# A change to a kernel

A Trainium2 kernel in Tile for eight cores. Each change is traced through the code before it is run; then its result is given, and at the end why.

## The inputs

From the reference program:

~~~python
kernel_name = 'mk_adaln_ffn_d1_seqx_r2_54912a'
_drawn_inputs = setup_float32
def setup_float32(seed: int=0):
    np.random.seed(seed)
    _w = jnp.asarray
    def _rec_inputs():
        import jax
        import jax.numpy as jnp
        _rk = jax.random.key(0)
        x = -7.109e-05 + 0.9999 * jax.random.normal(jax.random.fold_in(_rk, 1), (8, 512, 512), jnp.float32)
        _lenS = 512 - jax.random.randint(jax.random.fold_in(_rk, 7), (8,), 0, max(1, 512 // 4) + 1, jnp.int32)
        _lenS2 = 512 - jax.random.randint(jax.random.fold_in(_rk, 8), (8,), 0, max(1, 512 // 4) + 1, jnp.int32)
        cond_512 = 0.0061147 + 1.02565 * jax.random.normal(jax.random.fold_in(_rk, 11), (8, 256), jnp.float32)
        return (x, cond_512)
    x, cond_512 = _rec_inputs()
    def _L0_cond_setup():
        import jax, jax.numpy as jnp
        import numpy as np
        W_DIM = 256
        CLAMP = 256.0
        key = jax.random.key(0)
        ks = jax.random.split(key, 6)
        B, L, C = (8, 4096, 512)
        return {'x': jax.random.normal(ks[0], (B, L, C), dtype=jnp.float32), 'w': jax.random.normal(ks[1], (B, W_DIM), dtype=jnp.float32), 'weight': jax.random.normal(ks[2], (C, C), dtype=jnp.float32), 'bias': jax.random.normal(ks[3], (C,), dtype=jnp.float32), 'affine_w': jax.random.normal(ks[4], (C, W_DIM), dtype=jnp.float32), 'affine_b': jnp.ones((C,), dtype=jnp.float32)}
    _L0_cond_all = _L0_cond_setup()
    _L0_cond_in = {k: v for k, v in _L0_cond_all.items() if k in ('weight', 'bias', 'affine_w', 'affine_b')}
    del _L0_cond_all
    def _L0_ffn_setup():
        import jax, jax.numpy as jnp
        import numpy as np
        from math import ceil
        CAPACITY_FACTOR = 2.0
        MIN_CAPACITY = 4
        key = jax.random.key(0)
        ks = jax.random.split(key, 4)
        B, S, D, Di, E = (4, 1024, 512, 2048, 8)
        x = jax.random.normal(ks[0], (B, S, D), dtype=jnp.float32)
        Wr = jax.random.normal(ks[1], (D, E), dtype=jnp.float32) * D ** (-0.5)
        W1 = jax.random.normal(ks[2], (E, D, Di), dtype=jnp.float32) * D ** (-0.5)
        b1 = jnp.zeros((E, Di), dtype=jnp.float32)
        W2 = jax.random.normal(ks[3], (E, Di, D), dtype=jnp.float32) * Di ** (-0.5)
        b2 = jnp.zeros((E, D), dtype=jnp.float32)
        return {'x': x, 'Wr': Wr, 'W1': W1, 'b1': b1, 'W2': W2, 'b2': b2}
    _L0_ffn_all = _L0_ffn_setup()
    _L0_ffn_in = {k: v for k, v in _L0_ffn_all.items() if k in ('Wr', 'W1', 'b1', 'W2', 'b2')}
    del _L0_ffn_all
    return {'x': x, 'cond_512': cond_512, 'L0_cond_weight': _L0_cond_in['weight'], 'L0_cond_bias': _L0_cond_in['bias'], 'L0_cond_affine_w': _L0_cond_in['affine_w'], 'L0_cond_affine_b': _L0_cond_in['affine_b'], 'L0_ffn_Wr': _L0_ffn_in['Wr'], 'L0_ffn_W1': _L0_ffn_in['W1'], 'L0_ffn_b1': _L0_ffn_in['b1'], 'L0_ffn_W2': _L0_ffn_in['W2'], 'L0_ffn_b2': _L0_ffn_in['b2']}
def setup_float32(seed=0):
    import zlib
    import numpy as np
    out = dict(_drawn_inputs(seed))
    spreads = {'L0_cond_affine_b': (1.0, 0.2), 'L0_ffn_b1': (0.0, 0.272), 'L0_ffn_b2': (0.0, 0.1)}
    factors = {}
    for name, (base, spread) in spreads.items():
        noise = np.random.default_rng([zlib.crc32(name.encode()), seed]).standard_normal(out[name].shape)
        drawn = base * np.exp(spread * noise) if base else spread * noise
        out[name] = jnp.asarray(drawn.astype(out[name].dtype))
    for name, factor in factors.items():
        out[name] = (out[name] * factor).astype(out[name].dtype)
    return out
def setup_inputs():
    return {k: jnp.asarray(v).astype(jnp.bfloat16) for k, v in setup_float32(0).items()}
~~~

## The kernel

This version passes the check below. Parts that the changes do not touch are left out, as marked.

~~~python
import numpy as np
from concourse import mybir
import concourse.bass as bass
from concourse.libnrt import PhysicalAddress, get_dma_mask_from_physical, logical_to_physical_core_id
RG = [list(range(8))]
BF = mybir.dt.bfloat16
F16 = mybir.dt.float16
F32 = mybir.dt.float32
I16 = mybir.dt.int16
U32 = mybir.dt.uint32
ALU = mybir.AluOpType
ACT = mybir.ActivationFunctionType
AX = mybir.AxisListType
AXES = ("core_a", "core_b", "hbm")
PIECES = ((0, 256), (256, 128), (384, 128))
ROUNDS = 5
BITS = 4
def input_shard_spec():
    return {
        "x": (AXES, None, None),
        "cond_512": (AXES, None),
        "L0_ffn_W1": (AXES, None, None),
        "L0_ffn_b1": (AXES, None),
        "L0_ffn_W2": (AXES, None, None),
        "L0_ffn_b2": (AXES, None),
    }
def _pack(cols):
    out, off, o = [], {}, 0
    for n, a in cols.items():
        off[n] = (o, a.shape[1])
        o += a.shape[1]
        out.append(a)
    return np.concatenate(out, 1), off
def _consts():
    p = np.arange(128)
    f = {}
    f["ident"] = np.eye(128)
    f["rk"] = np.stack([(p % 16 + 1) * 2.0 ** (-BITS * (i + 1)) for i in range(ROUNDS)], 1)
    b = {}
    b["ident"] = np.eye(128)
    h = {}
    h["tri"] = (p[:, None] < p[None, :]) - 8192.0 * np.eye(128)
    h["ones"] = np.ones((128, 128))
    r = np.zeros((128, 16))
    r[p, p % 16] = 1.0
    h["r16"] = r
    fi = np.arange(32)
    h["row"] = p[:, None] * 4 + (fi % 4)[None, :] + 512 * (fi // 4)[None, :] - 2048
    jc = np.tile(np.repeat(np.arange(8) * 128 - 8192, 32), (128, 1))
    return _pack(f), _pack(b), _pack(h), jc.astype(np.int16)
def rows_to_owners(cc, sems, dense, rcv):
    n = 4 // len(rcv)
    rows = dense[:].rearrange("(s p t) d -> s p t d", s=8, p=128)
    for q, r in enumerate(rcv):
        inc = cc.remote_dma_broadcast_einops(
            r.rearrange("p s t d -> p s (t d)"),
            rows[:, :, q * n : (q + 1) * n, :].rearrange("s p t d -> s p (t d)"),
            remote_sem=sems[q], rearrange="R S p f -> S p R f",
        )
        cc.wait_inc(sems[q], inc, acquire=[r])
def to_rank0(tc, cc, sems, sent, fin, oall, order):
    for arm in tc.SwitchCoreId([mybir.EngineType.Pool]):
        rank = arm.logical % 8
        chip = [logical_to_physical_core_id(arm.logical - rank + r, arm.node_id_4, trn_type="TRN2") for r in range(8)]
        reach = [get_dma_mask_from_physical(src, chip[0]) for src in chip]
        masks = [sum(1 << e for e in [e for e in range(16) if m >> e & 1][:8]) for m in reach]
        pa = PhysicalAddress.from_phys(chip[0])
        for q in order:
            cc.remote_dma(
                oall[q][:, rank], fin[:, 2 * q : 2 * q + 2, :], remote_sem=sems[q], pid=pa.pnc, routing_id=pa.rid,
                dma_engine_mask=masks[rank], local_sem=sent,
            )
        cc.wait_inc(sent, 2 * bin(masks[rank]).count("1"), acquire_for_writing=[fin[:]])
        if rank == 0:
            for q in order:
                cc.wait_inc(sems[q], sum(bin(m).count("1") for m in masks), acquire=[oall[q][:]])
def kernel(tc, ins, outs):
    import ml_dtypes
    nc = tc.nc
    out = outs[0]
    (cf_np, cf_off), (cb_np, cb_off), (ch_np, ch_off), jc_np = _consts()
    cf_d = nc.inline_tensor(cf_np.astype(np.float32), name="constf")
    cb_d = nc.inline_tensor(cb_np.astype(ml_dtypes.bfloat16), name="constb")
    ch_d = nc.inline_tensor(ch_np.astype(np.float16), name="consth")
    jc_d = nc.inline_tensor(jc_np, name="constj")
    with (
        tc.sbuf_pool(name="sb", bufs=1) as sb,
        tc.tile_pool(name="dr", bufs=1, space=bass.MemoryType.DRAM) as dr,
    ):
        frctx = tc.tile_pool(name="fr", bufs=1)
        fr = frctx.__enter__()
# ... lines 92 to 100 stand in the diff
        ch = fr.tile([128, ch_np.shape[1]], F16, name="ch")
        cf = fr.tile([128, cf_np.shape[1]], F32, name="cf")
        jc = fr.tile([128, 256], I16, name="jc")
        bcol = sb.tile([128, 4], BF, name="bcol")
        wr = sb.tile([128, 4, 8], BF, name="wr")
        w1 = sb.tile([128, 4, 2048], BF, name="w1", tag="w1rcv")
        w2 = sb.tile([128, 16, 512], BF, name="w2")
        b1 = sb.tile([128, 16], BF, name="b1")
        b2 = sb.tile([128, 512], BF, name="b2")
        def CB(n):
            o, w = cb_off[n]
            return cb[:, o : o + w]
        def CH(n):
            o, w = ch_off[n]
            return ch[:, o : o + w]
# ... lines 116 to 274 stand in the diff
                sown[:], sc[:], remote_sem=cc.sems[0], rearrange="R p S t -> S p R t"
            )
            cc.wait_inc(cc.sems[0], inc, acquire=[sown[:]])
            inc = cc.remote_dma_broadcast_einops(
                yall[:].rearrange("(r p t) d -> r p (t d)", r=8, p=128), yr[:].rearrange("p t d -> p (t d)"),
                remote_sem=cc.sems[1], repeat="R p f -> S R p f",
            )
            cc.wait_inc(cc.sems[1], inc, acquire=[yall[:]])
# ... lines 283 to 292 stand in the diff
            src = so[:, 2 * th_ : 2 * th_ + 2].unsqueeze(3).to_broadcast([128, 2, 8, 16])
            if th_ == 0:
                nc.vector.tensor_copy(out=srp[:], in_=src)
            else:
                nc.scalar.copy(out=srp[:], in_=src)
# ... lines 298 to 304 stand in the diff
        lork = RK[:, 1:2]
        for i in range(ROUNDS):
            cnt = sb.tile([128, 1], F16, name="cnt", tag="cnt", bufs=2)
            jk = fr.tile([128, 512], BF, name="jk")
            nc.vector.tensor_scalar(
                out=jk[:], in0=prf, scalar1=th, scalar2=0.0, op0=ALU.is_ge, op1=ALU.add, accum_out=cnt[:]
            )
            if i > 0:
                lo2 = sb.tile([128, 1], F32, name=f"lo{i}")
                if lo is None:
                    nc.vector.tensor_scalar(out=lo2[:], in0=n[:], scalar1=step, scalar2=None, op0=ALU.mult)
                else:
                    nc.vector.tensor_scalar(out=lo2[:], in0=n[:], scalar1=step, scalar2=lo, op0=ALU.mult, op1=ALU.add)
                lo = lo2[:]
                lk = sb.tile([128, 1], F32, name=f"lk{i}")
                nxt = RK[:, i + 1 : i + 2] if i < ROUNDS - 1 else 2.0 ** (-BITS * ROUNDS)
                nc.vector.tensor_scalar(out=lk[:], in0=lo, scalar1=nxt, scalar2=None, op0=ALU.add)
                lork = lk[:]
            pc = ps.tile([128, 16], F32, name="pc", tag="sm")
            nc.tensor.matmul(pc[:], cnt[:].to_broadcast([128, 128]), CH("r16"), start=True, stop=True)
            warm_pe(3, pw)
            n = sb.tile([128, 1], F32, name=f"n{i}")
            jn = fr.tile([128, 16], F32, name="jn")
            nc.vector.tensor_scalar(
                out=jn[:], in0=pc[:], scalar1=1023.5, scalar2=0.0, op0=ALU.is_ge, op1=ALU.add, accum_out=n[:]
            )
            step = 2.0 ** (-BITS * (i + 1))
            th2 = sb.tile([128, 1], F32, name=f"th{i}")
            nc.vector.tensor_scalar(out=th2[:], in0=n[:], scalar1=step, scalar2=lork, op0=ALU.mult, op1=ALU.add)
            th = th2[:]
        lo2 = sb.tile([128, 1], F32, name="lo_last")
        nc.vector.tensor_scalar(out=lo2[:], in0=n[:], scalar1=step, scalar2=lo, op0=ALU.mult, op1=ALU.add)
        lo = lo2[:]
        mk = fr.tile([128, 64], F16, name="mk")
        nc.vector.tensor_scalar(out=mk[:, 0:32], in0=sv, scalar1=th, scalar2=None, op0=ALU.is_ge)
        nc.vector.scalar_tensor_tensor(
            out=mk[:, 32:64], in0=sv, scalar=lo, in1=mk[:, 0:32], op0=ALU.is_ge, op1=ALU.subtract
        )
        ptot = ps.tile([128, 64], F32, name="ptot", tag="sm")
        ptri = ps.tile([128, 64], F32, name="ptri", tag="sm")
        nc.tensor.matmul(ptot[:], CH("ones"), mk[:], start=True, stop=True)
        nc.tensor.matmul(ptri[:], CH("tri"), mk[:], start=True, stop=True)
        warm_pe(5, pw)
        scn = fr.tile([128, 65], F32, name="scn")
        nc.vector.memset(scn[:, 0:1], 0.0)
        nc.vector.tensor_tensor_scan(
            out=scn[:, 1:65], data0=ptot[:], data1=mk[:], initial=0.0, op0=ALU.add, op1=ALU.bypass
        )
        pos = fr.tile([128, 64], F32, name="pos")
        nc.vector.tensor_tensor(out=pos[:], in0=ptri[:], in1=scn[:, 0:64], op=ALU.add)
        posi = fr.tile([128, 32], I16, name="posi")
        nc.vector.tensor_tensor(out=posi[:], in0=pos[:, 0:32], in1=pos[:, 32:64], op=ALU.min)
        plo = fr.tile([128, 32], I16, name="plo")
        phi = fr.tile([128, 32], I16, name="phi")
        nc.vector.tensor_scalar(out=plo[:], in0=posi[:], scalar1=127, scalar2=None, op0=ALU.bitwise_and)
        nc.vector.tensor_scalar(out=phi[:], in0=posi[:], scalar1=-128, scalar2=None, op0=ALU.bitwise_and)
        ob = fr.tile([128, 8, 32], F16, name="ob")
        obr = fr.tile([128, 8, 32], F16, name="obr")
        oa = fr.tile([128, 128, 32], F16, name="oa")
        pi = ps.tile([128, 8], F32, name="pi", tag="sm")
        def lo_onehot(f0, f1):
            nc.vector.tensor_tensor(
                out=oa[:, :, f0:f1], in0=iot[:, :, f0:f1],
                in1=plo[:, f0:f1].unsqueeze(1).to_broadcast([128, 128, f1 - f0]), op=ALU.is_equal,
            )
        nc.vector.tensor_tensor(
            out=ob[:], in0=jc[:].rearrange("p (j f) -> p j f", f=32),
            in1=phi[:].unsqueeze(1).to_broadcast([128, 8, 32]), op=ALU.is_equal,
        )
        for f0 in range(0, 32, 8):
            lo_onehot(f0, f0 + 8)
            if f0 == 0:
                nc.vector.tensor_tensor(
                    out=obr[:], in0=ob[:], in1=CH("row").unsqueeze(1).to_broadcast([128, 8, 32]), op=ALU.mult
# ... lines 379 to 386 stand in the diff
        man0.__exit__(None, None, None)
        psctx.__exit__(None, None, None)
        frctx.__exit__(None, None, None)
        with (
            tc.tile_pool(name="ps2", bufs=2, space=bass.MemoryType.PSUM, reuse_waits="tile") as ps,
            tc.tile_pool(name="lt", bufs=1, reuse_waits="tile") as lt,
        ):
            man = tc.manual_schedule(
                engines={mybir.EngineType.Pool, mybir.EngineType.PE, mybir.EngineType.DVE}
            )
            man.__enter__()
            ysT = sb.tile([128, 4, 1024], BF, name="ysT")
            hT = lt.tile([128, 16, 1024], BF, name="hT")
            ysels = []
            for j in range(8):
                ysel = sb.tile([128, 512], BF, name=f"ysel{j}")
                ysels.append(ysel)
                nc.gpsimd.indirect_dma_start(
                    out=ysel[:], out_offset=None, in_=yall[:, :],
                    in_offset=bass.IndirectOffsetOnAxis(ap=idx[:, j : j + 1], axis=0),
                )
            G = sb.tile([128, 8], F32, name="G")
            for j in range(8):
                nc.gpsimd.indirect_dma_start(
                    out=G[:, j : j + 1], out_offset=None, in_=stab[:, :],
                    in_offset=bass.IndirectOffsetOnAxis(ap=idx[:, j : j + 1], axis=0),
                )
            b1f = sb.tile([128, 16], F32, name="b1f")
            nc.vector.tensor_copy(out=b1f[:], in_=b1[:])
            def rows_t(j):
                pt = ps.tile([128, 512], BF, name="pt2", tag="tp2")
                for d in range(4):
                    nc.tensor.transpose(
                        pt[:, d * 128 : (d + 1) * 128], ysels[j][:, d * 128 : (d + 1) * 128], CB("ident")
                    )
                nc.vector.tensor_copy(
                    out=ysT[:, :, j * 128 : (j + 1) * 128], in_=pt[:].rearrange("p (d s) -> p d s", d=4)
                )
            def ffn1(s0, sn, m):
                ph = ps.tile([128, 512], F32, name="ph", tag="mm2", bufs=6)
                for d in range(4):
                    nc.tensor.matmul(
                        ph[:, 0:sn], w1[:, d, m * 128 : (m + 1) * 128], ysT[:, d, s0 : s0 + sn],
                        start=(d == 0), stop=(d == 3),
                    )
                nc.scalar.activation(
                    out=hT[:, m, s0 : s0 + sn], in_=ph[:, 0:sn], func=ACT.Gelu, bias=b1f[:, m : m + 1]
                )
            rows_t(0)
            for m in range(16):
                ffn1(0, 128, m)
                if m in (2, 6, 10):
                    rows_t({2: 1, 6: 2, 10: 3}[m])
            for m in range(16):
                ffn1(128, 384, m)
                if m < 4:
                    rows_t(4 + m)
            nc.gpsimd.tensor_copy(out=w2[:, 0, 0:1], in_=ysels[7][:, 0:1])
            nc.sync.dma_start(out=w2[:], in_=ins["L0_ffn_W2"][0].rearrange("(t p) c -> p t c", p=128))
            zero = sb.tile([128, 512], BF, name="zero")
            nc.gpsimd.tensor_copy(out=zero[:, 0:1], in_=ysels[7][:, 0:1])
            nc.gpsimd.memset(zero[:], 0.0)
            dense = [dr.tile([4096, n], BF, name=f"dense{i}") for i, (_, n) in enumerate(PIECES)]
            for i, (_, n) in enumerate(PIECES):
                nc.sync.dma_start(
                    out=dense[i][:].rearrange("(p a b) d -> p a (b d)", p=128, b=512 // n),
                    in_=zero[:].unsqueeze(1).to_broadcast([128, 32 * n // 512, 512]),
                )
            oall = [[lt.tile([128, 8, 2, 256], BF, name=f"oall{h}_{q}") for q in range(2)] for h in range(2)]
            for o in oall[0] + oall[1]:
                nc.gpsimd.memset(o[:], 0.0)
            for m in range(16):
                ffn1(512, 512, m)
            gb2 = lt.tile([128, 8, 512], BF, name="gb2")
            for j in range(8):
                nc.vector.tensor_scalar(out=gb2[:, j, :], in0=b2[:], scalar1=G[:, j : j + 1], scalar2=None, op0=ALU.mult)
            rcv0 = sb.tile([128, 2, 8, 2, 256], BF, name="rcv0", tag="w1rcv")
            rcv = [
                [rcv0[:, q] for q in range(2)],
                [lt.tile([128, 8, 4, 128], BF, name="rcv1")],
# ... lines 467 to 470 left out
            def ffn2(i, j):
                c0, n = PIECES[i]
                po = ps.tile([128, 256], F32, name="po", tag="mm2", bufs=6)
# ... lines 474 to 478 left out
                ct = lt.tile([128, n], BF, name="ct", tag=f"ct{n}", bufs=8 if n == 256 else 16)
                nc.vector.scalar_tensor_tensor(
                    out=ct[:], in0=po[:, 0:n], scalar=G[:, j : j + 1], in1=gb2[:, j, c0 : c0 + n],
                    op0=ALU.mult, op1=ALU.add,
                )
                s = nc.gpsimd.indirect_dma_start(
                    out=dense[i][:, :], out_offset=bass.IndirectOffsetOnAxis(ap=idx[:, j : j + 1], axis=0),
                    in_=ct[:], in_offset=None,
                )
                for q in scat[i]:
                    tc.declare_no_dep(s.ins, q.ins, reason="rows of different slots are different rows")
                scat[i].append(s)
            def views(i, q):
# ... lines 492 to 494 left out
                return rcv[i][q][:], xn[:, ts, c0 : c0 + n], fin[c0 // 256][:, ts, c0 % 256 : c0 % 256 + n], [nt, n]
            def sum_pe(i, q):
                r, x, f, (nt, n) = views(i, q)
                pf = ps.tile([128, 512], F32, name="pf", tag="mm2", bufs=6)
                pv = pf[:, 0 : nt * n].rearrange("p (t d) -> p t d", t=nt)
                nc.tensor.matmul(pv, CB("ident"), x, start=True, stop=False)
                mms = []
                for k in range(8):
                    mms.append(nc.tensor.matmul(pv, CB("ident"), r[:, k], start=False, stop=(k == 7)))
                nc.scalar.copy(out=f, in_=pv)
                return mms[0], mms[-1]
            def sum_dve(i, q):
                r, x, f, (nt, n) = views(i, q)
                acc = lt.tile([128, nt, n], F32, name="acc", tag="acc", bufs=2)
                nc.vector.tensor_tensor(out=acc[:], in0=x, in1=r[:, 0], op=ALU.add)
                yield
                for k in range(1, 7):
                    nc.vector.tensor_tensor(out=acc[:], in0=acc[:], in1=r[:, k], op=ALU.add)
                    yield
                nc.vector.tensor_tensor(out=f, in0=acc[:], in1=r[:, 7], op=ALU.add)
                yield
            def store(h, order, after=None):
                for t in order:
# ... lines 518 to 521 left out
                    if after is not None:
                        tc.add_manual_dep(
                            st.ins, after.ins.name,
                            mybir.DependencyInfo(mybir.DependencyClass.Sync, mybir.DependencyReason.DATA),
                            reason="the last exchange goes first on the DMA engines",
# ... lines 527 to 532 left out
            ):
# ... lines 534 to 556 left out
                for _ in sum_dve(1, 0):
                    pass
                pw = ps.tile([128, 512], F32, name="pw", tag="mm2", bufs=6)
                for k in range(16):
                    nc.tensor.matmul(pw[:], CB("ident"), w2[:, k % 16, :], start=True, stop=True)
                first, _ = sum_pe(2, 0)
                store(0, (0,), first)
                _, last = sum_pe(2, 1)
                store(0, (1,), last)
# ... lines 566 to 568 left out
~~~

## The check

Each version is built for the chip and then run in the instruction-level simulator with its race detector on. The run must end, and the outputs must be finite and agree with the reference within bounds. A version can fail by a data race, a semaphore race, a deadlock, NaN or inf, wrong values, a read of memory that it has not written, or a refusal by the build. The simulator fills memory that was never written with NaN and refuses most reads of bytes that still belong to an earlier tile. Tile gives a tile its slot at its first write; tiles of one tag take their slots in the order in which the code first writes them, while other ready work may be reordered; a deadlock over slots is found when the kernel is built.

## Change 1, to the kernel above

~~~diff
--- before.py
+++ after.py
@@ -92,9 +92,8 @@
         psctx = tc.tile_pool(name="ps", bufs=2, space=bass.MemoryType.PSUM)
         ps = psctx.__enter__()
         aff = fr.tile([128, 4, 256], BF, name="aff")
-        condc = sb.tile([128, 2], BF, name="condc")
+        condb = fr.tile([128, 256], BF, name="condb")
         affb = fr.tile([128, 4], BF, name="affb")
-        affr = fr.tile([1, 512], BF, name="affr")
         wn = fr.tile([128, 4, 512], BF, name="wn")
         xn = sb.tile([128, 4, 512], BF, name="xn")
         cb = sb.tile([128, cb_np.shape[1]], BF, name="cb")
@@ -116,159 +115,210 @@
         def CF(n):
             o, w = cf_off[n]
             return cf[:, o : o + w]
+        w1v = ins["L0_ffn_W1"][0].rearrange("(t p) c -> p t c", p=128)
         with nc.allow_non_contiguous_dma(reason="small column loads"):
-            nc.scalar.dma_start(out=condc[:], in_=ins["cond_512"][0].rearrange("(k p) -> p k", p=128))
-            nc.sync.dma_start(out=cb[:], in_=cb_d[:])
-            nc.sync.dma_start(out=aff[:], in_=ins["L0_cond_affine_w"].rearrange("(t p) c -> p t c", p=128))
-            nc.scalar.dma_start(out=affr[:], in_=ins["L0_cond_affine_b"].rearrange("(o c) -> o c", o=1))
-            nc.scalar.dma_start(out=affb[:], in_=ins["L0_cond_affine_b"].rearrange("(t p) -> p t", p=128))
-            nc.sync.dma_start(out=wn[:], in_=ins["L0_cond_weight"].rearrange("(t p) c -> p t c", p=128))
-            nc.sync.dma_start(out=xn[:], in_=ins["x"][0].rearrange("(t p) c -> p t c", p=128))
-            nc.scalar.dma_start(out=bcol[:], in_=ins["L0_cond_bias"].rearrange("(t p) -> p t", p=128))
-            nc.scalar.dma_start(out=wr[:], in_=ins["L0_ffn_Wr"].rearrange("(t p) e -> p t e", p=128))
+            affv = ins["L0_cond_affine_w"].rearrange("(t p) c -> p t c", p=128)
+            wnv = ins["L0_cond_weight"].rearrange("(t p) c -> p t c", p=128)
+            xnv = ins["x"][0].rearrange("(t p) c -> p t c", p=128)
+            nc.sync.dma_start(out=condb[:], in_=ins["cond_512"][0:1, :].to_broadcast([128, 256]))
+            for h in range(2):
+                nc.sync.dma_start(out=aff[:, 2 * h : 2 * h + 2, :], in_=affv[:, 2 * h : 2 * h + 2, :])
+            for h in range(2):
+                nc.sync.dma_start(out=wn[:, :, h * 256 : h * 256 + 256], in_=wnv[:, :, h * 256 : h * 256 + 256])
+            for h in range(2):
+                nc.sync.dma_start(out=xn[:, :, h * 256 : h * 256 + 256], in_=xnv[:, :, h * 256 : h * 256 + 256])
+            nc.gpsimd.dma_start(out=cb[:], in_=cb_d[:])
+            nc.gpsimd.dma_start(out=affb[:], in_=ins["L0_cond_affine_b"].rearrange("(t p) -> p t", p=128))
+            nc.sync.dma_start(out=wr[:], in_=ins["L0_ffn_Wr"].rearrange("(t p) e -> p t e", p=128))
+            nc.sync.dma_start(out=bcol[:], in_=ins["L0_cond_bias"].rearrange("(t p) -> p t", p=128))
             nc.sync.dma_start(out=cf[:], in_=cf_d[:])
             nc.sync.dma_start(out=ch[:], in_=ch_d[:])
             nc.sync.dma_start(out=jc[:], in_=jc_d[:])
             nc.sync.dma_start(out=b1[:], in_=ins["L0_ffn_b1"][0].rearrange("(t p) -> p t", p=128))
             nc.sync.dma_start(out=b2[:], in_=ins["L0_ffn_b2"][0:1, :].to_broadcast([128, 512]))
-            nc.sync.dma_start(out=w1[:], in_=ins["L0_ffn_W1"][0].rearrange("(t p) c -> p t c", p=128))
+            nc.sync.dma_start(out=w1[:, :, 0:1024], in_=w1v[:, :, 0:1024])
         def warm_pe(n, acc):
             for _ in range(n):
                 nc.tensor.matmul(acc[:], CB("ident"), xn[:, 0, :], start=True, stop=True)
-        one16 = fr.tile([1, 128], BF, name="one16")
-        nc.vector.memset(one16[:], 16.0)
+        man0 = tc.manual_schedule(
+            engines={mybir.EngineType.PE, mybir.EngineType.DVE, mybir.EngineType.Activation}
+        )
+        man0.__enter__()
+        dz = fr.tile([128, 512], BF, name="dz")
+        nc.vector.memset(dz[:], 0.0)
         mhalf = fr.tile([128, 4], F32, name="mhalf")
         nc.vector.memset(mhalf[:], -0.5)
-        iot = fr.tile([128, 128, 32], I16, name="iot")
-        nc.gpsimd.iota(iot[:], pattern=[[1, 128], [0, 32]], base=0, channel_multiplier=0)
+        ones = fr.tile([128, 128], F32, name="ones")
+        nc.vector.memset(ones[:], 1.0)
+        eps = fr.tile([1, 4], F32, name="eps")
+        nc.vector.memset(eps[:], 1e-8)
         warm = fr.tile([128, 1], F32, name="warm")
         nc.scalar.activation(out=warm[:], in_=mhalf[:, 0:1], func=ACT.Exp)
-        pa = ps.tile([128, 2, 512], BF, name="pa", tag="tp")
-        for k in range(2):
-            for c in range(4):
-                nc.tensor.transpose(pa[:, k, c * 128 : (c + 1) * 128], aff[:, c, k * 128 : (k + 1) * 128], CB("ident"))
-        affT = fr.tile([128, 2, 512], BF, name="affT")
-        nc.vector.tensor_copy(out=affT[:, 0, :], in_=pa[:, 0, :])
-        nc.scalar.copy(out=affT[:, 1, :], in_=pa[:, 1, :])
-        psr = ps.tile([128, 512], F32, name="psr", tag="mm")
-        for k in range(2):
-            nc.tensor.matmul(
-                psr[:], condc[:, k : k + 1].to_broadcast([128, 128]), affT[:, k, :], start=(k == 0), stop=False
-            )
-        nc.tensor.matmul(psr[:], one16[:], affr[:], start=False, stop=True)
-        psc = ps.tile([128, 4], F32, name="psc", tag="sm")
+        pz = ps.tile([128, 512], F32, name="pz", tag="mm", bufs=4)
+        def spin(n):
+            for _ in range(n):
+                nc.tensor.matmul(pz[:], dz[:, 0:128], dz[:], start=True, stop=True)
+        spin(8)
+        sacc = fr.tile([128, 4], F32, name="sacc")
+        jst = fr.tile([128, 256], BF, name="jst")
         for c in range(4):
-            for k in range(2):
-                nc.tensor.matmul(
-                    psc[:, c : c + 1], affT[:, k, c * 128 : (c + 1) * 128], condc[:, k : k + 1],
-                    start=(k == 0), stop=(k == 1),
-                )
+            nc.vector.scalar_tensor_tensor(
+                out=jst[:], in0=aff[:, c, :], scalar=1.0, in1=condb[:], op0=ALU.mult, op1=ALU.mult,
+                accum_out=sacc[:, c : c + 1],
+            )
         sty = sb.tile([128, 4], F32, name="sty")
-        nc.vector.scalar_tensor_tensor(out=sty[:], in0=psc[:], scalar=1.0 / 16.0, in1=affb[:], op0=ALU.mult, op1=ALU.add)
+        nc.vector.scalar_tensor_tensor(
+            out=sty[:], in0=sacc[:], scalar=1.0 / 16.0, in1=affb[:], op0=ALU.mult, op1=ALU.add
+        )
         biasf = sb.tile([128, 4], F32, name="biasf")
         nc.gpsimd.tensor_copy(out=biasf[:], in_=bcol[:])
-        ss = sb.tile([128, 4], F32, name="ss")
-        jsq = fr.tile([128, 512], BF, name="jsq")
-        for o in range(4):
-            ws = fr.tile([128, 512], F32, name="ws", tag="ws", bufs=2)
-            nc.vector.scalar_tensor_tensor(
-                out=ws[:], in0=wn[:, o, :], scalar=1.0 / 16.0, in1=psr[:], op0=ALU.mult, op1=ALU.mult
-            )
-            nc.scalar.activation(out=jsq[:], in_=ws[:], func=ACT.Square, accum_out=ss[:, o : o + 1])
-        dco = sb.tile([128, 4], F32, name="dco")
-        nc.vector.tensor_scalar(out=ss[:], in0=ss[:], scalar1=1e-8, scalar2=None, op0=ALU.add)
-        nc.gpsimd.tensor_tensor(out=dco[:], in0=ss[:], in1=mhalf[:], op=ALU.pow)
+        nwr = fr.tile([128, 4, 8], BF, name="nwr")
+        nc.gpsimd.tensor_scalar(out=nwr[:], in0=wr[:], scalar1=-1.0, scalar2=None, op0=ALU.mult)
         wT = fr.tile([128, 4, 512], BF, name="wT")
         xT = fr.tile([128, 4, 512], BF, name="xT")
-        for c in range(4):
+        sq = fr.tile([128, 4, 512], F32, name="sq")
+        pw_ = [None, None]
+        pss = ps.tile([128, 4], F32, name="pss", tag="sm")
+        pl = ps.tile([128, 4, 8], F32, name="pl", tag="sm")
+        def w_tr(c):
+            if c % 2 == 0:
+                pw_[c // 2] = ps.tile([128, 2, 512], BF, name=f"pwt{c}", tag="mm", bufs=4)
+            for o in range(4):
+                nc.tensor.transpose(
+                    pw_[c // 2][:, c % 2, o * 128 : (o + 1) * 128], wn[:, o, c * 128 : (c + 1) * 128], CB("ident")
+                )
+        def w_ev(c):
+            src = pw_[c // 2][:, c % 2, :]
+            nc.vector.tensor_scalar(out=wT[:, c, :], in0=src, scalar1=sty[:, c : c + 1], scalar2=None, op0=ALU.mult)
+            nc.scalar.activation(out=sq[:, c, :], in_=src, func=ACT.Square, scale=sty[:, c : c + 1])
+        def x_tr(c):
             pt = ps.tile([128, 512], BF, name="pt", tag="tp")
             for t in range(4):
                 nc.tensor.transpose(pt[:, t * 128 : (t + 1) * 128], xn[:, t, c * 128 : (c + 1) * 128], CB("ident"))
-            if c % 2:
-                nc.scalar.copy(out=xT[:, c, :], in_=pt[:])
-            else:
-                nc.vector.tensor_copy(out=xT[:, c, :], in_=pt[:])
-        for c in range(4):
+            nc.vector.tensor_copy(out=xT[:, c, :], in_=pt[:])
+        def ss_mm(c):
+            for o in range(4):
+                nc.tensor.matmul(
+                    pss[:, o : o + 1], sq[:, c, o * 128 : (o + 1) * 128], ones[:, 0:1], start=False, stop=(c == 3 and o == 3)
+                )
+        py = [None] * 4
+        def y_mm(o, cs):
+            if py[o] is None:
+                py[o] = ps.tile([128, 512], F32, name=f"py{o}", tag="mm", bufs=4)
+            for c in cs:
+                nc.tensor.matmul(py[o][:], wT[:, c, o * 128 : (o + 1) * 128], xT[:, c, :], start=(c == 0), stop=(c == 3))
+        w_tr(0)
+        w_tr(1)
+        nc.tensor.matmul(pss[:], ones[0:1, :], eps[:], start=True, stop=False)
+        w_ev(0)
+        w_ev(1)
+        w_tr(2)
+        w_tr(3)
+        w_ev(2)
+        ss_mm(0)
+        x_tr(0)
+        x_tr(1)
+        w_ev(3)
+        ss_mm(1)
+        ss_mm(2)
+        x_tr(2)
+        x_tr(3)
+        ss_mm(3)
+        dco = sb.tile([128, 4], F32, name="dco")
+        ss = fr.tile([128, 4], F32, name="ss")
+        nc.vector.tensor_copy(out=ss[:], in_=pss[:])
+        nc.gpsimd.tensor_tensor(out=dco[:], in0=ss[:], in1=mhalf[:], op=ALU.pow)
+        y_mm(0, range(4))
+        y_mm(1, range(4))
+        wd = fr.tile([128, 2, 4, 8], BF, name="wd")
+        wdf = fr.tile([128, 4, 8], F32, name="wdf")
+        dbc = dco[:].unsqueeze(2).to_broadcast([128, 4, 8])
+        nc.vector.tensor_tensor(out=wd[:, 0], in0=wr[:], in1=dbc, op=ALU.mult)
+        nc.vector.tensor_tensor(out=wdf[:], in0=wr[:], in1=dbc, op=ALU.mult)
+        nc.vector.tensor_tensor(out=wd[:, 1], in0=wdf[:], in1=wd[:, 0], op=ALU.subtract)
+        zb = fr.tile([128, 4, 512], BF, name="zb")
+        yT = fr.tile([128, 4, 512], BF, name="yT")
+        def z_ev(o):
+            nc.scalar.activation(
+                out=zb[:, o, :], in_=py[o][:], func=ACT.Identity, scale=dco[:, o : o + 1], bias=biasf[:, o : o + 1]
+            )
+        def clip(o):
+            nc.vector.tensor_scalar(
+                out=yT[:, o, :], in0=zb[:, o, :], scalar1=256.0, scalar2=-256.0, op0=ALU.min, op1=ALU.max
+            )
+        def pe_mm(src, w, o, last=False):
+            for t in range(4):
+                nc.tensor.matmul(
+                    pl[:, t, :], src[:, o, t * 128 : (t + 1) * 128], w[:, o, :], start=False, stop=(last and t == 3)
+                )
+        pA = ps.tile([128, 4, 8], F32, name="pA", tag="sm")
+        nc.tensor.matmul(pA[:].rearrange("p c e -> p (c e)"), dz[:, 0:128], dz[:, 0:32], start=True, stop=False)
+        for o in range(4):
+            nc.tensor.matmul(
+                pl[:], bcol[:, o : o + 1].to_broadcast([128, 128]), wr[:, o : o + 1, :].to_broadcast([128, 4, 8]),
+                start=(o == 0), stop=False,
+            )
+        y_mm(2, range(4))
+        for k in range(2):
+            for c in range(4):
+                for o in range(4):
+                    nc.tensor.matmul(
+                        pA[:, c, :], wn[:, o, c * 128 : (c + 1) * 128], wd[:, k, o, :],
+                        start=False, stop=(k == 1 and c == 3 and o == 3),
+                    )
+        z_ev(0)
+        z_ev(1)
+        clip(0)
+        y_mm(3, range(4))
+        af = fr.tile([128, 4, 8], F32, name="af")
+        A = fr.tile([128, 2, 4, 8], BF, name="A")
+        sbc = sty[:].unsqueeze(2).to_broadcast([128, 4, 8])
+        nc.vector.tensor_tensor(out=A[:, 0], in0=pA[:], in1=sbc, op=ALU.mult)
+        nc.vector.tensor_tensor(out=af[:], in0=pA[:], in1=sbc, op=ALU.mult)
+        nc.vector.tensor_tensor(out=A[:, 1], in0=af[:], in1=A[:, 0], op=ALU.subtract)
+        clip(1)
+        z_ev(2)
+        clip(2)
+        z_ev(3)
+        pe_mm(zb, nwr, 0)
+        pe_mm(yT, wr, 0)
+        for k in range(2):
+            for c in range(4):
+                pe_mm(xT, A[:, k], c)
+        pe_mm(zb, nwr, 1)
+        pe_mm(yT, wr, 1)
+        pe_mm(zb, nwr, 2)
+        pe_mm(yT, wr, 2)
+        clip(3)
+        pe_mm(zb, nwr, 3)
+        pe_mm(yT, wr, 3, last=True)
+        lg = fr.tile([128, 4, 8], F32, name="lg")
+        mx = fr.tile([128, 4], F32, name="mx")
+        ex = fr.tile([128, 4, 8], F32, name="ex")
+        sm = fr.tile([128, 4], F32, name="sm_")
+        sc = sb.tile([128, 8, 4], F32, name="sc")
+        sown = sb.tile([128, 8, 4], F32, name="sown")
+        yr = fr.tile([128, 4, 512], BF, name="yr")
+        def yr_tr(t):
             pt = ps.tile([128, 512], BF, name="pt", tag="tp")
             for o in range(4):
-                nc.tensor.transpose(pt[:, o * 128 : (o + 1) * 128], wn[:, o, c * 128 : (c + 1) * 128], CB("ident"))
-            if c % 2:
-                nc.scalar.activation(out=wT[:, c, :], in_=pt[:], func=ACT.Identity, scale=sty[:, c : c + 1])
-            else:
-                nc.vector.tensor_scalar(
-                    out=wT[:, c, :], in0=pt[:], scalar1=sty[:, c : c + 1], scalar2=None, op0=ALU.mult
-                )
-        wd = fr.tile([128, 4, 16], BF, name="wd")
-        wdf = fr.tile([128, 4, 8], F32, name="wdf")
-        dbc = dco[:].unsqueeze(2).to_broadcast([128, 4, 8])
-        nc.vector.tensor_tensor(out=wdf[:], in0=wr[:], in1=dbc, op=ALU.mult)
-        nc.vector.tensor_copy(out=wd[:, :, 0:8], in_=wdf[:])
-        nc.vector.tensor_tensor(out=wd[:, :, 8:16], in0=wdf[:], in1=wd[:, :, 0:8], op=ALU.subtract)
-        pA = ps.tile([128, 4, 16], F32, name="pA", tag="sm")
-        for c in range(4):
-            for o in range(4):
-                nc.tensor.matmul(pA[:, c, :], wn[:, o, c * 128 : (c + 1) * 128], wd[:, o, :], start=(o == 0), stop=(o == 3))
-        pb = ps.tile([128, 8], F32, name="pb", tag="sm")
-        for o in range(4):
-            nc.tensor.matmul(pb[:], bcol[:, o : o + 1].to_broadcast([128, 128]), wr[:, o, :], start=(o == 0), stop=(o == 3))
-        brow = fr.tile([128, 8], F32, name="brow")
-        nc.scalar.copy(out=brow[:], in_=pb[:])
-        alo = fr.tile([128, 4, 8], F32, name="alo")
-        af = fr.tile([128, 4, 8], F32, name="af")
-        A = fr.tile([128, 4, 16], BF, name="A")
-        sbc = sty[:].unsqueeze(2).to_broadcast([128, 4, 8])
-        nc.vector.tensor_copy(out=alo[:], in_=pA[:, :, 8:16])
-        nc.vector.tensor_tensor(out=af[:], in0=pA[:, :, 0:8], in1=alo[:], op=ALU.add)
-        nc.vector.tensor_tensor(out=af[:], in0=af[:], in1=sbc, op=ALU.mult)
-        nc.vector.tensor_copy(out=A[:, :, 0:8], in_=af[:])
-        nc.vector.tensor_tensor(out=A[:, :, 8:16], in0=af[:], in1=A[:, :, 0:8], op=ALU.subtract)
-        pl = ps.tile([128, 4, 16], F32, name="pl", tag="sm")
-        for t in range(4):
-            for c in range(4):
-                nc.tensor.matmul(pl[:, t, :], xT[:, c, t * 128 : (t + 1) * 128], A[:, c, :], start=(c == 0), stop=(c == 3))
-        lg = fr.tile([128, 4, 8], F32, name="lg")
-        nc.vector.tensor_tensor(
-            out=lg[:], in0=pl[:, :, 0:8], in1=brow[:].unsqueeze(1).to_broadcast([128, 4, 8]), op=ALU.add
-        )
-        nc.vector.tensor_tensor(out=lg[:], in0=lg[:], in1=pl[:, :, 8:16], op=ALU.add)
-        yT = fr.tile([128, 4, 512], BF, name="yT")
-        exc = fr.tile([128, 4, 512], BF, name="exc")
-        for o in range(4):
-            py = ps.tile([128, 512], F32, name="py", tag="mm")
-            for c in range(4):
-                nc.tensor.matmul(py[:], wT[:, c, o * 128 : (o + 1) * 128], xT[:, c, :], start=(c == 0), stop=(c == 3))
-            zb = fr.tile([128, 512], BF, name="zb", tag="zb", bufs=2)
-            nc.scalar.activation(
-                out=zb[:], in_=py[:], func=ACT.Identity, scale=dco[:, o : o + 1], bias=biasf[:, o : o + 1]
-            )
-            nc.vector.tensor_scalar(
-                out=yT[:, o, :], in0=zb[:], scalar1=256.0, scalar2=-256.0, op0=ALU.min, op1=ALU.max
-            )
-            nc.vector.tensor_tensor(out=exc[:, o, :], in0=zb[:], in1=yT[:, o, :], op=ALU.subtract)
-        pe = ps.tile([128, 4, 8], F32, name="pe", tag="sm")
-        for t in range(4):
-            for o in range(4):
-                nc.tensor.matmul(pe[:, t, :], exc[:, o, t * 128 : (t + 1) * 128], wr[:, o, :], start=(o == 0), stop=(o == 3))
-        nc.vector.tensor_tensor(out=lg[:], in0=lg[:], in1=pe[:], op=ALU.subtract)
-        mx = fr.tile([128, 4], F32, name="mx")
-        nc.vector.tensor_reduce(out=mx[:], in_=lg[:], axis=AX.X, op=ALU.max)
-        nc.vector.tensor_tensor(out=lg[:], in0=lg[:], in1=mx[:].unsqueeze(2).to_broadcast([128, 4, 8]), op=ALU.subtract)
-        ex = fr.tile([128, 4, 8], F32, name="ex")
+                nc.tensor.transpose(pt[:, o * 128 : (o + 1) * 128], yT[:, o, t * 128 : (t + 1) * 128], CB("ident"))
+            return pt
+        nc.vector.tensor_reduce(out=mx[:], in_=pl[:], axis=AX.X, op=ALU.max)
+        nc.vector.tensor_tensor(out=lg[:], in0=pl[:], in1=mx[:].unsqueeze(2).to_broadcast([128, 4, 8]), op=ALU.subtract)
         nc.scalar.activation(out=ex[:], in_=lg[:], func=ACT.Exp)
-        sm = fr.tile([128, 4], F32, name="sm_")
         nc.vector.tensor_reduce(out=sm[:], in_=ex[:], axis=AX.X, op=ALU.add)
         nc.vector.reciprocal(out=sm[:], in_=sm[:])
-        sc = sb.tile([128, 8, 4], F32, name="sc")
         nc.vector.tensor_tensor(
             out=sc[:].rearrange("p e t -> p t e"), in0=ex[:], in1=sm[:].unsqueeze(2).to_broadcast([128, 4, 8]), op=ALU.mult
         )
-        sown = sb.tile([128, 8, 4], F32, name="sown")
-        yr = fr.tile([128, 4, 512], BF, name="yr")
-        for t in range(4):
-            pt = ps.tile([128, 512], BF, name="pt", tag="tp")
-            for o in range(4):
-                nc.tensor.transpose(pt[:, o * 128 : (o + 1) * 128], yT[:, o, t * 128 : (t + 1) * 128], CB("ident"))
-            nc.scalar.copy(out=yr[:, t, :], in_=pt[:])
+        nc.scalar.copy(out=yr[:, 0, :], in_=yr_tr(0)[:])
+        nc.scalar.copy(out=yr[:, 1, :], in_=yr_tr(1)[:])
+        nc.vector.tensor_copy(out=yr[:, 2, :], in_=yr_tr(2)[:])
+        nc.vector.tensor_copy(out=yr[:, 3, :], in_=yr_tr(3)[:])
+        spin(10)
+        iot = fr.tile([128, 128, 32], I16, name="iot")
+        nc.gpsimd.iota(iot[:], pattern=[[1, 128], [0, 32]], base=0, channel_multiplier=0)
         yall = dr.tile([4096, 512], BF, name="yall")
         with tc.collective(replica_groups=RG, shared_outs=[sown[:], yall[:]], sems=2, stream="a") as cc:
             inc = cc.remote_dma_broadcast_einops(
@@ -283,10 +333,9 @@
         stab = dr.tile([4096, 1], F32, name="stab")
         with nc.allow_non_contiguous_dma(reason="four scores at a time"):
             nc.sync.dma_start(out=stab[:].rearrange("(b p t) o -> p b (t o)", b=8, p=128), in_=sown[:])
-        man0 = tc.manual_schedule(engines={mybir.EngineType.PE, mybir.EngineType.DVE})
-        man0.__enter__()
+        nc.sync.dma_start(out=w1[:, :, 1024:2048], in_=w1v[:, :, 1024:2048])
         sv = sown[:].rearrange("p r t -> p (r t)")
-        pr = ps.tile([128, 4, 128], F32, name="pr", tag="pr", bufs=1)
+        pr = ps.tile([128, 4, 128], F32, name="pr", tag="mm", bufs=4)
         so = sown[:].rearrange("p b t -> p t b")
         for th_ in range(2):
             srp = fr.tile([128, 2, 8, 16], F32, name=f"srp{th_}")
@@ -298,7 +347,7 @@
             for t in range(2):
                 nc.tensor.transpose(pr[:, th_ * 2 + t, :], srp[:, t].rearrange("p g r -> p (g r)"), CF("ident"))
         prf = pr[:].rearrange("p a b -> p (a b)")
-        pw = ps.tile([128, 512], F32, name="pw", tag="mm")
+        pw = ps.tile([128, 512], F32, name="pw", tag="mm", bufs=4)
         RK = CF("rk")
         th = RK[:, 0:1]
         lo = None
@@ -379,8 +428,6 @@
                 )
             for f in range(f0, f0 + 8):
                 nc.tensor.matmul(pi[:], oa[:, :, f], obr[:, :, f], start=(f == 0), stop=(f == 31))
-            if f0 < 24:
-                warm_pe(1, pw)
         idx = sb.tile([128, 8], U32, name="idx")
         nc.vector.tensor_scalar(out=idx[:], in0=pi[:], scalar1=2048.0, scalar2=None, op0=ALU.add)
         warm_pe(11, pw)
~~~

### Trace

1. The diff in order.
 - Tiles: `condc` and `affr` go; `condb` [128,256] BF enters `fr`.
 - Loads: `aff`, `wn`, `xn` come in halves; `cb` and `affb` move to the gpsimd queue; `w1` loads columns 0:1024 here and 1024:2048 after `stab`.
 - `man0` opens earlier and gains Activation. New: `dz`, `ones`, `eps`, `pz`.
 - Style becomes `scalar_tensor_tensor` with `accum_out`. Square sums become matmuls into `pss` (tag "sm").
 - Logits accumulate in `pl` and `pA` ("sm"). `pwt0`, `pwt2`, `py0`-`py3`, `pr`, `pw`, `pz` share "mm", bufs=4.
 - Softmax reads `pl`. `iot` moves later. One `warm_pe(1, pw)` goes.

2. PSUM space. "tp" 2 banks, "mm" 4, "sm" 2, and tag "pr" is gone: 8 banks of 2 KiB. `pwt` is 2*512*2 = 2048 bytes, `py` is 512*4 = 2048, and `pl` is 128 bytes padded to a bank. Exactly eight, so it fits.

3. Do the four "mm" slots deadlock, given that `spin(10)` writes `pz` late? First writes run pz, pwt0, pwt2, py0, filling four. `pz` stays live until `spin(10)`. Slots come from a free pool, so py1 need not have pz's slot.
 - py1 needs pwt0 gone; its readers are `w_ev(0)` and `w_ev(1)`, traced before.
 - py2 needs pwt2 gone; its readers are `w_ev(2)` and `w_ev(3)`, also earlier.
 - py3 takes the slot of py0 after `z_ev(0)`, which stands before `y_mm(3, range(4))`. That activation needs `dco`, which comes from `pss` through the DVE copy and the Pool `pow`, none of them waiting on py3.
 - pr and pw come after all z_ev and the spin.
 Every releasing access stands earlier in code than the write that needs it.

4. Tag "sm", two slots. First writes are pss (eps matmul), pA (dz matmul), then pl (bcol matmul), although `pl` is declared before `pA`. pl takes the pss slot after `nc.vector.tensor_copy(out=ss[:], in_=pss[:])`. That copy waits on `ss_mm(3)`, already earlier on PE. Later `pc` takes the pA slot, last read by the `af` operation, then pl's slot after `lg`. No cycle.

5. Tag "tp", two slots. Trip x_tr(2) waits for the DVE copy of x_tr(0). DVE order is w_ev(0), w_ev(1), w_ev(2), xT0, xT1, w_ev(3), xT2, xT3. None before xT0 needs x_tr(2): `w_ev(2)` needs only w_tr(2) and w_tr(3). yr_tr(2) waits for the scalar copy of yr_tr(0), which ACT runs after Exp, which needs `pl` finished. PE has by then issued every pl matmul. The manual orders of three engines follow one code order, so they are mutually consistent.

6. `pss` bits. `nc.tensor.matmul(pss[:], ones[0:1, :], eps[:], start=True, stop=False)` clears the bank's bits and writes 1e-8 in columns 0..3. Each `ss_mm` is start=False on one column: bits are set, so it adds. Does any other start fall in this bank? w_tr, x_tr and spin write "mm" and "tp" tiles, and pA has the other "sm" bank. Stop falls only on (3,3); the Trainium skill's PSUM page states that last_mm has no observable effect on hardware. Contents: sq[c-partition, c, o] transposed against ones gives sum over c for output o, the layout `dco` needs, with 1e-8 included.

7. `pA`. The zeros matmul `dz[:, 0:128], dz[:, 0:32]` with start=True covers all 32 columns; 2*4*4 = 32 additions follow with start=False. `dz` was memset. Good.

8. `pl`. The bcol matmuls at o=0 start over [128,4,8] with `wr` broadcast over t; o=1..3 add. Then `pe_mm` adds to pl[:, t, :]: zb by nwr, yT by wr, xT by A[:, k]. The sum is x·A + b·wr - (zb - yT)·wr, the former expression with `exc` split. Since zb and yT are equal unless clipped, cancellation in FP32 leaves rounding of about 1e-7. A hi/lo pair still carries the router weights.

9. Is style unchanged? Formerly psc/16 + affb; now sacc[:, c] = sum of aff[:, c, :]*condb on partition p, the same channel c*128+p. Products are BF inputs into an FP32 accumulator; `sacc` is F32 and only junk `jst` is BF. Would `accum_out` fold with op1=mult? In `cnt` and `n` the second operation is add, so those lines do not settle it, and the Trainium skill says only that an accumulator output exists for such an op. The intent is a sum; this is left as residual risk. Row norm: ws was wn*psr/16, with psr carrying 16*affb, that is wn*sty; now Square with scale=sty gives the same square, reading PSUM bf16, a legal read.

10. PSUM conflicts. `w_ev` has DVE and ACT reading one bank. Both accesses are on one tensor, and the same-bank tracker serializes two engines there. w_tr(2) and w_tr(3) both precede w_ev(2).

11. Operand rules. Pool touches `ss`, `mhalf`, `wr`, `bcol`, all SBUF; the PSUM sum is first copied to `ss`, so `pow` is legal. DVE takes one PSUM input each time (pA with sbc, pl with mx). FP32 matmuls have both operands F32. `eps` and `ones[0:1]` start at partition 0. `pl` as a 3D output of 32 columns fits a bank. gpsimd DMAs `cb` and `affb` do not cast.

12. First reads. CB("ident") is written by the gpsimd DMA and tracked. `iot` is now written after spin but before `lo_onehot`. `w1` second half is written on sync before ffn1 reads column 1024 at m=8; the dependency is on the tile. `wn` halves: w_tr(0) and w_tr(1) read columns 0:256, the first half. `nwr` is written before pe_mm.

13. SBUF in `fr`. Added: condb 512, dz 1024, ones 512, sq 8192, zb net 2048, nwr 64, plus a few small tiles. Removed: affr 1024, affT 2048, ws 4096, jsq 1024, exc 4096, one16 256. Growth is near zero.

14. Does the collective inside `man0` block? Its remote DMA calls name Pool-side work; PE, DVE and ACT wait only on `sown`, first through `srp`, after yr and sc are evacuated. The sender needs `yr` and `sc`, both earlier in code. Closed.

15. Forecast: no certain fault. The riskiest new access is start=False accumulation into the recycled pl bank, closed by `start=(o == 0)` over all 32 columns before any `pe_mm`. What remains is the accumulator semantics of step 9 and the held pz slot of step 3. A pass is expected.

Verdict before the run: it passes the check (chance of passing: 84 in 100).

### Result

The version passed the check.

## Why change 1 passed

A near version was refused by the build:

~~~text
ValueError: I-243 (InstTensorTensor): ins[0], tensor 'pss_173', is in PSUM, which the Pool engine (nc.gpsimd) cannot read or write, and the compiler refuses it. Issue this instruction on nc.vector or nc.scalar, or give it a tensor in SBUF
~~~

From that version to this one:

~~~diff
--- before.py
+++ after.py
@@ -200,5 +200,5 @@
             for o in range(4):
                 nc.tensor.matmul(
-                    pss[:, o : o + 1], sq[:, c, o * 128 : (o + 1) * 128], ones[:, 0:1], start=False, stop=(c == 3)
+                    pss[:, o : o + 1], sq[:, c, o * 128 : (o + 1) * 128], ones[:, 0:1], start=False, stop=(c == 3 and o == 3)
                 )
         py = [None] * 4
@@ -226,5 +226,7 @@
         ss_mm(3)
         dco = sb.tile([128, 4], F32, name="dco")
-        nc.gpsimd.tensor_tensor(out=dco[:], in0=pss[:], in1=mhalf[:], op=ALU.pow)
+        ss = fr.tile([128, 4], F32, name="ss")
+        nc.vector.tensor_copy(out=ss[:], in_=pss[:])
+        nc.gpsimd.tensor_tensor(out=dco[:], in0=ss[:], in1=mhalf[:], op=ALU.pow)
         y_mm(0, range(4))
         y_mm(1, range(4))
~~~

The easiest place to break is the normaliser. The old kernel took `ss` from `accum_out=ss[:, o : o + 1]`, an SBUF tile, so the Pool `pow` read SBUF. The new code sums the squares on the PE into `pss`, a PSUM tile, while `pow` stays on Pool. `nc.vector.tensor_copy(out=ss[:], in_=pss[:])` moves the sum to SBUF first, and `in0=ss[:]` then gives Pool a legal operand.

The near version had `in0=pss[:]`. Its message names `InstTensorTensor`, `ins[0]`, tensor `pss_173`, and says Pool cannot read or write PSUM. The Trainium skill's PSUM page states the same rule for GpSimd. The narrower `stop` in `ss_mm` also differs, but the message does not mention it, and that edit alone is not run. By the same page `last_mm` has no observable effect on hardware.

The sum is also sound: one `start=True` matmul over `pss[:]` writes 1e-8 in all four columns, and the sixteen `start=False` matmuls add to it. No other start falls in that bank while it is live, so no column's partial sum loses its bits.

On a chip. No chip run of this version is shown, and a pass in the simulator leaves that open.

The trace in hindsight. Step 11 decided it: it saw that the PSUM sum is "first copied to `ss`, so `pow` is legal", the exact line the near version lacks. Step 6 closed the accumulation, and step 3 and step 4 closed the slots.

No step that the verdict rests on is false. Step 1 is wrong in one phrase: logits accumulate in `pl` only, while `pA` accumulates the products of `wn` and `wd` from which `A` is made. Recounted: eight banks; 32 additions into `pA`; in step 13, 12352 bytes listed as added against 12544 removed.

Step 8's "about 1e-7" was an estimate, not derived. Step 9 left open whether `accum_out` with `op1=ALU.mult` sums; the pass within bounds settles that for the simulator only. The held `pz` slot, named in step 15, is settled too, since the build found no slot deadlock.

To carry over. When a reduction moves from an SBUF accumulator output to a PE sum in PSUM, check which engine reads the result next: a Pool instruction needs a copy to SBUF by the Vector or Scalar engine first.
